# A change to a kernel

A Trainium2 kernel in raw Bass. Each change is traced through the code before it is run; then its result is given, and at the end why.

## The inputs

From the reference program:

~~~python
kernel_name = 'mk_seq_postln_d1_jaxref_r8_1b7d3c'
_drawn_inputs = setup_inputs
def setup_inputs(seed: int=0):
    np.random.seed(seed)
    _w = jnp.asarray
    def _L0_attn_setup():
        import jax, jax.numpy as jnp
        import numpy as np
        H, P, N, DM = (32, 64, 64, 128)
        DI = H * P
        TH = H * (N // 2)
        DPROJ = 2 * DI + 2 * N + H + TH + H
        def _rms(x, w, eps=1e-05):
            return x * jax.lax.rsqrt(jnp.mean(x * x, -1, keepdims=True) + eps) * w
        key = jax.random.key(seed)
        ks = jax.random.split(key, 5)
        return {'u': jax.random.normal(ks[0], (2, 256, DM), jnp.float32), 'in_proj_w': jax.random.normal(ks[1], (DPROJ, DM), jnp.float32) * (1.0 / np.sqrt(DM)), 'dt_bias': jax.random.normal(ks[2], (H,), jnp.float32), 'A_log': jnp.log(jax.random.uniform(ks[3], (H,), jnp.float32, 1.0, 16.0)), 'D': jnp.ones((H,), jnp.float32), 'B_norm_w': jnp.ones((N,), jnp.float32), 'C_norm_w': jnp.ones((N,), jnp.float32), 'B_bias': jnp.ones((H, N), jnp.float32), 'C_bias': jnp.ones((H, N), jnp.float32), 'norm_w': jnp.ones((DI,), jnp.float32), 'out_proj_w': jax.random.normal(ks[4], (DM, DI), jnp.float32) * (1.0 / np.sqrt(DI))}
    _L0_attn_in = _L0_attn_setup()
    def _L0_ffn_setup():
        import jax, jax.numpy as jnp
        import numpy as np
        TOP_K = 2
        CAP_FACTOR = 1.25
        MIN_CAPACITY = 4
        key = jax.random.key(seed)
        k1, k2, k3, k4 = jax.random.split(key, 4)
        B, T, C, E = (8, 256, 128, 8)
        x = jax.random.normal(k1, (B, T, C), dtype=jnp.float32)
        w_g = jax.random.normal(k2, (E, C), dtype=jnp.float32) * 0.02
        c_fc = jax.random.normal(k3, (E, C, 4 * C), dtype=jnp.float32) * 0.02
        c_proj = jax.random.normal(k4, (E, 4 * C, C), dtype=jnp.float32) * 0.02
        return {'x': x, 'w_g': w_g, 'c_fc': c_fc, 'c_proj': c_proj}
    _L0_ffn_in = _L0_ffn_setup()
    _d = {'L0_attn_u': _L0_attn_in['u'], 'L0_attn_in_proj_w': _L0_attn_in['in_proj_w'], 'L0_attn_dt_bias': _L0_attn_in['dt_bias'], 'L0_attn_A_log': _L0_attn_in['A_log'], 'L0_attn_D': _L0_attn_in['D'], 'L0_attn_B_norm_w': _L0_attn_in['B_norm_w'], 'L0_attn_C_norm_w': _L0_attn_in['C_norm_w'], 'L0_attn_B_bias': _L0_attn_in['B_bias'], 'L0_attn_C_bias': _L0_attn_in['C_bias'], 'L0_attn_norm_w': _L0_attn_in['norm_w'], 'L0_attn_out_proj_w': _L0_attn_in['out_proj_w'], 'L0_ffn_w_g': _L0_ffn_in['w_g'], 'L0_ffn_c_fc': _L0_ffn_in['c_fc'], 'L0_ffn_c_proj': _L0_ffn_in['c_proj']}
    _x0 = _d['L0_attn_u']
    _d['L0_attn_u'] = jax.random.normal(jax.random.fold_in(jax.random.key(seed), 1), (8, 256, 128), dtype=_x0.dtype)
    del _x0
    return _d
def setup_inputs(seed=0):
    import zlib
    import numpy as np
    out = dict(_drawn_inputs(seed))
    spreads = {'L0_attn_D': (1.0, 0.6),
     'L0_attn_B_norm_w': (1.0, 0.6),
     'L0_attn_C_norm_w': (1.0, 0.6),
     'L0_attn_B_bias': (1.0, 0.6),
     'L0_attn_C_bias': (1.0, 0.6),
     'L0_attn_norm_w': (1.0, 0.2)}
    factors = {'L0_ffn_w_g': 3.229, 'L0_ffn_c_fc': 3.105, 'L0_ffn_c_proj': 2.85}
    for name, (base, spread) in spreads.items():
        noise = np.random.default_rng([zlib.crc32(name.encode()), seed]).standard_normal(out[name].shape)
        drawn = base * np.exp(spread * noise) if base else spread * noise
        out[name] = jnp.asarray(drawn.astype(out[name].dtype))
    for name, factor in factors.items():
        out[name] = (out[name] * factor).astype(out[name].dtype)
    return out
~~~

## The kernel

This version passes the check below. Parts that the changes do not touch are left out, as marked.

~~~python
from contextlib import ExitStack
import concourse.bass as bass
import numpy as np
from concourse import mybir
F32 = mybir.dt.float32
BF16 = mybir.dt.bfloat16
U32 = mybir.dt.uint32
ALU = mybir.AluOpType
ACT = mybir.ActivationFunctionType
AX = mybir.AxisListType
BATCH, L, DM = 8, 256, 128
H, P, N = 32, 64, 64
DI = H * P
NH = N // 2
TOK = BATCH * L
TP = 128
NT = TOK // TP
TB = L // TP
EXP, TOPK, FF = 8, 2, 4 * DM
CAP = max(4, int(1.25 * TOK * TOPK / EXP))
EPS = 1e-5
HALVES = 2
HU = H // HALVES
HQ = 128 // NH
PU = HU // 2
UNITS = BATCH * HALVES
DU = HU * P
W_S = L + TP
CR = 3 * HU
CN = 64
ROUND = float(1.5 * 2 ** 23)
TWO_PI = float(np.nextafter(np.float32(2 * np.pi), np.float32(0)))
HALF_PI = float(np.float32(np.pi / 2))
NEG = -1e30
def sbuf(nc, stack, name, shape, dt=F32):
    return stack.enter_context(nc.sbuf_tensor(name, shape, dt))
def semaphores(nc, stack, names):
    return {n: stack.enter_context(nc.semaphore(n)) for n in names.split()}
def setup_phase(nc, ins, keep, dram):
    CHUNKS = 4
    TC = TOK // CHUNKS
    st = ExitStack()
    with st:
# ... lines 44 to 78 left out
        ps = [st.enter_context(nc.psum_tensor(f"su_ps{i}", [128, 512], F32)) for i in range(6)]
        pb = [st.enter_context(nc.psum_tensor(f"su_pb{i}", [128, 1024], BF16)) for i in range(2)]
# ... lines 81 to 86 left out
        RW = 2 * N + 4 * H
# ... lines 88 to 125 left out
        def _(pool):
            done = [0]
            def alone(ins_):
                done[0] += 1
                ins_.then_inc(s["su_set"], 1)
                pool.wait_ge(s["su_set"], done[0])
            P_ = nc.gpsimd
# ... lines 133 to 137 left out
            alone(P_.memset(keep["LS"][0:64], 1.0))
            alone(P_.memset(keep["half_pi"][:], HALF_PI))
            pool.wait_ge(s["su_small"], 16 * 8)
            P_.tensor_tensor(bcp[0:N], bbT[0:N], bcT[0:N], ALU.mult).then_inc(s["su_bcp"], 1)
            pool.wait_ge(s["su_bcp"], 1)
            for i in range(2):
                alone(P_.memset(keep["rh"][i][0:64], 0.0))
            pool.wait_ge(s["su_wbias"], 16)
            for k in (1, 3):
                for q in (0, 64):
                    alone(P_.tensor_scalar(keep["bias"][q:q + NH, k, :], keep["bias"][q:q + NH, k, :], -1.0, None, ALU.mult))
            pool.wait_ge(s["su_sg"], 2)
            pool.wait_ge(s["su_ln"], 2)
            P_.tensor_tensor(gam[:], sg[:, :, 0, :], dt2[:, :, 0, :], ALU.mult).then_inc(s["su_gam"], 1)
            P_.tensor_tensor(sg[:, :, 1, :], sg[:, :, 1, :], dt2[:, :, 1, :], ALU.mult).then_inc(s["su_gam"], 1)
            pool.wait_ge(s["su_gam"], 2)
            P_.tensor_tensor(keep["w"][:], gam[:], sg[:, :, 1, :], ALU.add).then_inc(s["su_gam"], 1)
            pool.wait_ge(s["su_nb"], 2 * NT)
            P_.tensor_tensor(cb[:], nb[:, :, 0, :], nb[:, :, 1, :], ALU.mult).then_inc(s["su_cb"], 1)
            alone(P_.memset(keep["Cr"][0:64, :, 1, :], 0.0))
            alone(P_.memset(keep["Cr"][64:128, :, 0, :], 0.0))
            pool.wait_ge(s["su_wout"], 32)
            alone(P_.tensor_tensor(keep["w_out"][:], keep["w_out"][:], keep["norm_w"][:].unsqueeze(2).to_broadcast([128, DI // 128, DM]), ALU.mult))
            pool.wait_ge(s["su_gam"], 3)
        @blk.tensor
        def _(pe):
            pe.wait_ge(s["su_wsm"], 16)
            pe.wait_ge(s["su_set"], 1)
            pe.wait_ge(s["su_u0"], 16)
            for i in range(NT):
                p, half = divmod(i, 2)
                if (i + 1) * TP % TC == 0 and i < NT - 1:
                    pe.wait_ge(s[f"su_u{(i + 1) * TP // TC}"], 16)
                if p >= 4 and half == 0:
                    pe.wait_ge(s["su_raw_act" if p % 2 == 0 else "su_raw_dve"], (p - 4) // 2 + 1)
                o = ps[p % 4][:, half * RW:(half + 1) * RW]
                nc.tensor.matmul(o[:, 0:2 * N + 2 * H], uT[:, i * TP:(i + 1) * TP], wsm[:], start=True, stop=True)
                last = nc.tensor.matmul(o[:, 2 * N + 2 * H:RW], uT[:, i * TP + 1:(i + 1) * TP + 1], wsm[:, 2 * N:2 * N + 2 * H], start=True, stop=True)
                if half:
                    last.then_inc(s["su_raw_ps"], 1)
            pe.wait_ge(s["su_small"], 16 * 8)
            pe.wait_ge(s["su_bcp"], 1)
            pe.wait_ge(s["su_set"], 5)
            pe.wait_ge(s["su_raw_act"], 4)
            pe.wait_ge(s["su_raw_dve"], 4)
            nc.tensor.matmul(ps[5][:, 0:H], ones[:], bcp[:], start=True, stop=True).then_inc(s["su_kb_ps"], 1)
            pe.wait_ge(s["su_dA"], 2)
            nc.tensor.matmul(ps[4][:, 0:256], tri[:], dA[:, 0], start=True, stop=True)
            nc.tensor.matmul(ps[4][:, 256:512], tri[:], dA[:, 1], start=True, stop=False)
            nc.tensor.matmul(ps[4][:, 256:512], ones[:], dA[:, 0], start=False, stop=True).then_inc(s["su_cA_ps"], 1)
            pe.wait_ge(s["su_ident"], 16)
            for i in range(NT):
                pe.wait_ge(s["su_nb"], 2 * i + 2)
                last = nc.tensor.transpose(ps[i // 4][:, (i % 4) * 128:(i % 4 + 1) * 128], nb[:, i], keep["ident"][:])
                if i % 4 == 3:
                    last.then_inc(s["su_v_ps"], 1)
            pe.wait_ge(s["su_kb_ps"], 2)
            for i in range(NT):
                if i % 4 == 0:
                    pe.wait_ge(s["su_vT"], i // 4 + 1)
                last = nc.tensor.matmul(ps[5][:, i * H:(i + 1) * H], vT[:, i * TP:(i + 1) * TP], bcT[:], start=True, stop=True)
            last.then_inc(s["su_bc_ps"], 1)
            pe.wait_ge(s["su_identb"], 16)
            pe.wait_ge(s["su_cs"], 1)
            for i in range(8):
                if i >= 2:
                    pe.wait_ge(s["su_ct_dve" if i % 2 else "su_ct_act"], 2 * (i // 2))
                for q in range(4):
                    last = nc.tensor.transpose(pb[i % 2][:, q * 128:(q + 1) * 128], cs[:, 2 * i + q % 2, q // 2, :], keep["ident_b"][:])
                last.then_inc(s["su_ct_ps"], 1)
        def decay_rows(eng, copy, i, ready):
            eng.wait_ge(s["su_ct_ps"], i + 1)
            src = pb[i % 2][:, 0:512].rearrange("p (f t) -> p f t", f=2)
            copy(cT[:, :, i * 256:(i + 1) * 256], src[0:64]).then_inc(ready, 1)
            copy(keep["LS"][64:128, :, i * 256:(i + 1) * 256], src[64:128]).then_inc(ready, 1)
        @blk.scalar
        def _(act):
            A = nc.scalar
            def ones_of_heads(i):
                A.activation(keep["rh"][i][64:128], keep["hot"][64:128].unsqueeze(2).to_broadcast([64, HU, L]), ACT.Copy).then_inc(s["su_ones"], 1)
            act.wait_ge(s["su_hot"], 16)
            ones_of_heads(0)
            for p in range(0, NT // 2, 2):
                act.wait_ge(s["su_raw_ps"], p + 1)
                A.activation(raw[:, 2 * p:2 * p + 2, :].rearrange("p a c -> p (a c)"), ps[p % 4][:], ACT.Copy).then_inc(s["su_raw_act"], 1)
            act.wait_ge(s["su_raw_act"], 4)
            act.wait_ge(s["su_raw_dve"], 4)
            A.activation(sq[:].rearrange("p t k n -> p t (k n)"), raw[:, :, BC], ACT.Square).then_inc(s["su_sq"], 1)
            A.activation(sg[:, :, 0, :], raw[:, :, LAM], ACT.Sigmoid).then_inc(s["su_sg"], 1)
            A.activation(sg[:, :, 1, :], raw[:, :, LAM1], ACT.Sigmoid, scale=-1.0).then_inc(s["su_sg"], 1)
            act.wait_ge(s["su_x2"], 2)
            A.activation(ab2[:], x2[:], ACT.Abs).then_inc(s["su_abs"], 1)
            act.wait_ge(s["su_abs"], 1)
            act.wait_ge(s["su_small"], 16 * 8)
            A.activation(expa[:], alog[:], ACT.Exp).then_inc(s["su_expa"], 1)
            A.activation(ab2[:], ab2[:], ACT.Exp, scale=-1.0).then_inc(s["su_ex"], 1)
            act.wait_ge(s["su_ex"], 1)
            A.activation(ab2[:], ab2[:], ACT.Ln, bias=1.0).then_inc(s["su_ln"], 1)
            act.wait_ge(s["su_ms"], 1)
            A.activation(rs[:], nt[:], ACT.Sqrt).then_inc(s["su_rs"], 1)
            act.wait_ge(s["su_scan"], BATCH)
            A.activation(cum[:], cum[:], ACT.Copy, scale=float(1 / (2 * np.pi))).then_inc(s["su_cum"], 1)
            ones_of_heads(1)
            for q in range(4):
                t = slice(q * 512, (q + 1) * 512)
                act.wait_ge(s["su_v_ps"], q + 1)
                A.activation(vT[:, t], ps[q][:], ACT.Copy).then_inc(s["su_vT"], 1)
                A.activation(vN[:, t], ps[q][:], ACT.Copy, scale=-1.0).then_inc(s["su_vN"], 1)
            for i in range(0, 8, 2):
                decay_rows(act, lambda o, i_: A.activation(o, i_, ACT.Copy), i, s["su_ct_act"])
        @blk.vector
        def _(dve):
            chain = [0]
            def link(ins_):
                chain[0] += 1
                ins_.then_inc(s["su_dve"], 1)
                dve.wait_ge(s["su_dve"], chain[0])
            V = nc.vector
            dve.wait_ge(s["su_set"], 2)
            for c in range(CHUNKS):
                dve.wait_ge(s[f"su_u{c}"], 16)
                for b in range(c * BATCH // CHUNKS, (c + 1) * BATCH // CHUNKS):
                    V.tensor_tensor_scan(cum[:, b * L:(b + 1) * L], uni[:], uT[:, b * L:(b + 1) * L], 0.0, ALU.mult, ALU.add).then_inc(s["su_scan"], 1)
            for p in range(1, NT // 2, 2):
                dve.wait_ge(s["su_raw_ps"], p + 1)
                V.tensor_copy(raw[:, 2 * p:2 * p + 2, :].rearrange("p a c -> p (a c)"), ps[p % 4][:]).then_inc(s["su_raw_dve"], 1)
            dve.wait_ge(s["su_raw_dve"], 4)
            dve.wait_ge(s["su_raw_act"], 4)
            dve.wait_ge(s["su_small"], 16 * 8)
            for k, c in enumerate((DT, DT1)):
                V.tensor_tensor(x2[:, :, k, :], raw[:, :, c], dtb[:].unsqueeze(1).to_broadcast([128, NT, H]), ALU.add).then_inc(s["su_x2"], 1)
            dve.wait_ge(s["su_kb_ps"], 1)
            V.tensor_copy(kbc[:], ps[5][:, 0:H]).then_inc(s["su_kb_ps"], 1)
            dve.wait_ge(s["su_sq"], 1)
            link(V.tensor_reduce(ss[:], sq[:], AX.X, ALU.add))
            link(V.tensor_scalar(ms[:], ss[:], 1.0 / N, EPS, ALU.mult, ALU.add))
            V.reciprocal(nt[:], ms[:]).then_inc(s["su_ms"], 1)
            dve.wait_ge(s["su_ln"], 1)
            dve.wait_ge(s["su_x2"], 2)
            V.scalar_tensor_tensor(dt2[:], x2[:], 0.0, ab2[:], ALU.max, ALU.add).then_inc(s["su_ln"], 1)
            dve.wait_ge(s["su_ln"], 2)
            dve.wait_ge(s["su_expa"], 1)
            for a in range(2):
                V.scalar_tensor_tensor(dA[:, a], dt2[:, :, 0, :].rearrange("p (b a) h -> p b a h", a=2)[:, :, a, :],
                                       -1.0, expa[:].unsqueeze(1).to_broadcast([128, BATCH, H]), ALU.mult, ALU.mult).then_inc(s["su_dA"], 1)
            dve.wait_ge(s["su_rs"], 1)
            link(V.tensor_tensor(nt[:], rs[:], rs[:], ALU.mult))
            link(V.tensor_tensor(nt[:], nt[:], ms[:], ALU.mult))
            link(V.tensor_scalar(nt[:], nt[:], -0.5, 1.5, ALU.mult, ALU.add))
            link(V.tensor_tensor(rs[:], rs[:], nt[:], ALU.mult))
            for i in range(NT):
                for k in range(2):
                    V.scalar_tensor_tensor(nb[:, i, k, :], raw[:, i, k * N:(k + 1) * N], rs[:, i, k:k + 1], nw[:, k, :], ALU.mult, ALU.mult).then_inc(s["su_nb"], 1)
            dve.wait_ge(s["su_cA_ps"], 1)
            dve.wait_ge(s["su_set"], 4)
            re = rem[:].rearrange("p a b f h -> p a b (f h)")
            csv = cs[:].rearrange("p (b a) f c -> p a b f c", a=2)
            ca = ps[4][:].rearrange("p (a b h) -> p a b h", a=2, h=H)
            def part(k, a):
                return csv[:, a, :, :, k * HU:(k + 1) * HU]
            def heads(x, a):
                return x[:, a].rearrange("p b (f h) -> p b f h", f=HALVES)
            for k in range(3):
                for a in range(2):
                    n = V.tensor_copy(part(k, a), heads(ca if k == 0 else re, a))
                    if a:
                        link(n)
                    else:
                        chain[0] += 1
                        n.then_inc(s["su_dve"], 1)
                if k == 2:
                    break
                for a in range(2):
                    n = V.tensor_tensor(heads(re, a), heads(ca if k == 0 else re, a), part(k, a), ALU.subtract)
                    if a:
                        link(n)
                    else:
                        chain[0] += 1
                        n.then_inc(s["su_dve"], 1)
            V.tensor_scalar(cs[:, :, :, CN:CN + CR], cs[:, :, :, 0:CR], -1.0, None, ALU.mult).then_inc(s["su_cs"], 1)
            dve.wait_ge(s["su_cb"], 1)
            link(V.tensor_reduce(bcd[:], cb[:], AX.X, ALU.add))
            dve.wait_ge(s["su_bc_ps"], 1)
            dve.wait_ge(s["su_kb_ps"], 2)
            dve.wait_ge(s["su_gam"], 1)
            own = keep["own"]
            tokens = [128, NT, H]
            link(V.tensor_tensor(own[:], ps[5][:].rearrange("p (t h) -> p t h", h=H), bcd[:].unsqueeze(2).to_broadcast(tokens), ALU.add))
            decay_rows(dve, V.tensor_copy, 1, s["su_ct_dve"])
            link(V.tensor_tensor(own[:], own[:], kbc[:].unsqueeze(1).to_broadcast(tokens), ALU.add))
            decay_rows(dve, V.tensor_copy, 3, s["su_ct_dve"])
            link(V.tensor_tensor(own[:], own[:], gam[:], ALU.mult))
            decay_rows(dve, V.tensor_copy, 5, s["su_ct_dve"])
            link(V.tensor_tensor(own[:], own[:], dsk[:].unsqueeze(1).to_broadcast(tokens), ALU.add))
            decay_rows(dve, V.tensor_copy, 7, s["su_ct_dve"])
def attention_phase(nc, ins, keep, dram):
    AHEAD = 7
    RING = AHEAD + 1
    FIRST = 4
    TURNED = 4
    EARLY = 8
    ROTATED = 3
    ANGLES = HU - 3
    EXPS = [[] for _ in range(HU)]
    for i in range(HU):
        EXPS[FIRST + i * (HU - FIRST) // HU].append(AHEAD + i)
    ROTATE = [[] for _ in range(HU)]
    for i in range(HU):
        ROTATE[TURNED + i * (HU - TURNED) // HU].append(divmod(i, 2))
    TURN = {2 * j + 5: j for j in range(PU - 2)}
    st = ExitStack()
    with st:
        ub, cb_ = keep["u0"], keep["cum0"]
        v = sbuf(nc, st, "at_v", [128, 4, L])
        rh, Cr = keep["rh"], keep["Cr"]
        sc = sbuf(nc, st, "at_sc", [128, 2, 2, 2, L])
        sc2 = sbuf(nc, st, "at_sc2", [128, 4, 2, 2, L])
        tmp = sbuf(nc, st, "at_tmp", [128, 2, 4, L])
        Br = sbuf(nc, st, "at_B", [128, PU, L])
        ex = sbuf(nc, st, "at_ex", [128, RING, W_S])
        G = sbuf(nc, st, "at_G", [128, 2, W_S])
        xw = sbuf(nc, st, "at_xw", [128, 2, TB, DU])
        xo = sbuf(nc, st, "at_xo", [128, 2, TB, DU])
        sz = sbuf(nc, st, "at_sz", [128, 2, TB, DU])
        yz = sbuf(nc, st, "at_yz", [128, TB, DU])
        yT = sbuf(nc, st, "at_yT", [128, PU, L])
        junk = sbuf(nc, st, "at_junk", [128, DU // 2], BF16)
        pp, pc, pe_ = ([st.enter_context(nc.psum_tensor(f"at_{n}{i}", [128, 512], F32)) for i in range(2)] for n in ("pp", "pc", "pe"))
        py = st.enter_context(nc.psum_tensor("at_py", [128, 512], F32))
        pt = st.enter_context(nc.psum_tensor("at_pt", [128, 512], F32))
        s = semaphores(nc, st, "c_low u_in cum_in v_in rh_early rh_late rh_in0 rh_in1 th_ps z_ps x_ps dup0 dup1 dup2 dup3 whole_ok r_ok abs_ok sc_ok zc_ok silu_ok "
                               "xw_ok xs_ok xo_ok rope_ok b_ok c_ok e_ps e_ok c_ps g_ok y_ps y1_ok y2_ok t_ps t_ok sq_ok o_ps o_ok")
        blk = st.enter_context(nc.Block())
        w_theta, w_x, w_z, w_out = keep["w_theta"], keep["w_x"], keep["w_z"], keep["w_out"]
        bias, mask, identb, ident, LS = keep["bias"], keep["mask"], keep["ident_b"], keep["ident"], keep["LS"]
        def slots(eng, slot):
            slot(0, 0, 0, 0, 1)
            with eng.Fori(1, BATCH - 1) as b:
                slot(2 * b - 1, 1, b - 1, b, b)
                slot(2 * b, 0, b, b, b + 1)
            slot(UNITS - 3, 1, BATCH - 2, BATCH - 1, BATCH - 1)
            slot(UNITS - 2, 0, BATCH - 1, BATCH - 1, None)
            slot(UNITS - 1, 1, BATCH - 1, None, None)
        @blk.sync
        def _(sp):
            def load_sums(b):
                sp.dma_start(cb_[:], dram["cum"][:, bass.ds(b * L, L)]).then_inc(s["cum_in"], 16)
            def load_u(b):
                sp.dma_start(ub[:], ins["uT"][:, bass.ds(b * L, L)]).then_inc(s["u_in"], 16)
            def load_rows(b):
                for d in range(2):
                    sp.dma_start(v[d * N:(d + 1) * N], dram["v"][:, :, bass.ds(b * L, L)].rearrange("k r t -> r k t")).then_inc(s["v_in"], 16)
            def load_decays(par, b, heads, arrived):
                for h in heads:
                    sp.dma_start(rh[par][h:CR:HU, h, :], dram["cT"][par, h:CR:HU, bass.ds(b * L, L)]).then_inc(s[arrived], 16)
            def duplicate(a, g):
                sp.wait_ge(s["sc_ok"], 4 * a + 2 * g + 2)
                if isinstance(a, int) and a == 1:
                    sp.wait_ge(s["rope_ok"], 4 * g + 4)
                for c in range(2):
                    for k in range(2):
                        p = (2 * c + k) * NH
                        for half in range(2):
                            sp.dma_start(sc2[k * 2 * NH + half * NH:k * 2 * NH + (half + 1) * NH, 2 * g + c], sc[p:p + NH, g]).then_inc(s[f"dup{2 * g + c}"], 16)
            def slot(n, par, bn, ba, bc):
                if ba is None:
                    return
                duplicate(n + 1, 0)
                if not first(n):
                    sp.wait_ge(s["e_ps"], HU * n)
                load_decays(1 - par, ba, range(HU), f"rh_in{1 - par}")
                duplicate(n + 1, 1)
                if par == 0 and bc is not None:
                    sp.wait_ge(s["th_ps"], 2 * (n + 2))
                    load_sums(bn + 1)
                    sp.wait_ge(s["z_ps"], 4 * (n + 2))
                    load_u(bn + 1)
                    sp.wait_ge(s["rope_ok"], PU * (n + 2))
                    load_rows(bn + 1)
            load_rows(0)
            load_decays(0, 0, range(EARLY), "rh_early")
            duplicate(0, 0)
            duplicate(0, 1)
            load_decays(0, 0, range(EARLY, HU), "rh_late")
            slots(sp, slot)
        @blk.tensor
        def _(pe):
            def angles(a, par, b, g):
                if g == 0 and not first(b):
                    pe.wait_ge(s["cum_in"], 16 * b)
                if not first(a):
                    pe.wait_ge(s["zc_ok"], 4 * a + g - 1)
                for k in range(2):
                    j = par * HU // HQ + 2 * g + k
                    last = nc.tensor.matmul(pp[g][:, k * L:(k + 1) * L], w_theta[:, j * 128:(j + 1) * 128], cb_[:],
                                            start=True, stop=True)
                last.then_inc(s["th_ps"], 1)
            def project(a, par, b, q, w_, ready, done, before):
                tt, c = divmod(q, 2)
                if q < 2:
                    pe.wait_ge(s[before], 2 * a + q + 1 if before == "r_ok" else 4 * a + q + 3)
                else:
                    pe.wait_ge(s[done], 4 * a + q - 1)
                if done == "xs_ok" and q == 0 and not first(b):
                    pe.wait_ge(s["u_in"], 16 * b)
                o = par * DU + c * 512
                nc.tensor.matmul(pp[q % 2][:], ub[:, tt * TP:(tt + 1) * TP], w_[:, o:o + 512], start=True, stop=True).then_inc(s[ready], 1)
            def decay(n, par, b, h):
                if first(n):
                    if h in (0, EARLY):
                        pe.wait_ge(s["rh_late" if h else "rh_early"], 16 * (HU - EARLY if h else EARLY))
                elif h == 0:
                    pe.wait_ge(s[f"rh_in{par}"], 16 * HU * (b + par))
                if not (first(n) and h < 2):
                    pe.wait_ge(s["e_ok"], HU * n + h - 1)
                e = pe_[h % 2]
                nc.tensor.matmul(e[:, 0:L], LS[:, par, bass.ds(b * L, TP)], rh[par][:, h, :], start=True, stop=False)
                nc.tensor.matmul(e[:, 0:TP], identb[:], mask[:], start=False, stop=True)
                nc.tensor.matmul(e[:, L:W_S], LS[:, par, bass.ds(b * L + TP, TP)], rh[par][:, h, TP:L], start=True, stop=False)
                nc.tensor.matmul(e[:, L:W_S], identb[:], mask[:], start=False, stop=True).then_inc(s["e_ps"], 1)
            def scores(n, h):
                j, k = divmod(h, 2)
                if k == 0:
                    pe.wait_ge(s["c_ok"], PU * n + j + 1)
                if not (first(n) and h < 2):
                    pe.wait_ge(s["g_ok"], HU * n + h - 1)
                c = pc[h % 2]
                nc.tensor.matmul(c[:, 0:L], Br[:, j, 0:TP], Cr[:, j, k, :], start=True, stop=True)
                nc.tensor.matmul(c[:, L:W_S], Br[:, j, TP:L], Cr[:, j, k, TP:L], start=True, stop=True).then_inc(s["c_ps"], 1)
            def output(n, par, h):
                j, k = divmod(h, 2)
                if h == 0:
                    pe.wait_ge(s["xw_ok"], 4 * n + 4)
                pe.wait_ge(s["g_ok"], HU * n + h + 1)
                if k == 0 and not (first(n) and j == 0):
                    pe.wait_ge(s["y1_ok"], PU * n + j)
                y = py[:, 0:L].rearrange("p (a c) -> p a c", a=TB)[:, :, k * P:(k + 1) * P]
                g = G[:, h % 2]
                c = slice(h * P, (h + 1) * P)
                nc.tensor.matmul(y[:, 0], g[:, 0:TP], xw[:, par, 0, c], start=True, stop=True)
                nc.tensor.matmul(y[:, 1], g[:, TP:L], xw[:, par, 0, c], start=True, stop=False)
                nc.tensor.matmul(y[:, 1], g[:, L:W_S], xw[:, par, 1, c], start=False, stop=True).then_inc(s["y_ps"], 1)
            def turn(n, j):
                pe.wait_ge(s["y2_ok"], PU * n + j + 1)
                if j > 0:
                    pe.wait_ge(s["t_ok"], PU * n + j)
                elif not first(n):
                    pe.wait_ge(s["o_ok"], n)
                for tt in range(TB):
                    last = nc.tensor.transpose(pt[:, tt * TP:(tt + 1) * TP], yz[:, tt, j * 128:(j + 1) * 128], ident[:])
                last.then_inc(s["t_ps"], 1)
            def project_out(n, par):
                pe.wait_ge(s["t_ok"], PU * n + PU)
                for k in range(PU):
                    last = nc.tensor.matmul(pt[:, 0:L], w_out[:, par * PU + k, :], yT[:, k, :], start=(k == 0), stop=(k == PU - 1))
                last.then_inc(s["o_ps"], 1)
            def slot(n, par, bn, ba, bc):
                a, pa = n + 1, 1 - par
                for h in range(HU):
                    scores(n, h)
                    if h >= 1:
                        output(n, par, h - 1)
                    elif not first(n):
                        output(n - 1, pa, HU - 1)
                    if ANGLES <= h < ANGLES + 2 and bc is not None:
                        angles(n + 2, par, bc, h - ANGLES)
                    if not first(n):
                        if h in (1, 2):
                            turn(n - 1, PU - 3 + h)
                        if h == 4:
                            project_out(n - 1, pa)
                    if h in TURN:
                        turn(n, TURN[h])
                    for i in EXPS[h]:
                        if i < HU:
                            decay(n, par, bn, i)
                        elif ba is not None:
                            decay(a, pa, ba, i - HU)
                    if ba is not None:
                        if 5 <= h < 9:
                            project(a, pa, ba, h - 5, w_x, "x_ps", "xs_ok", "r_ok")
                        elif 9 <= h < 13:
                            project(a, pa, ba, h - 9, w_z, "z_ps", "zc_ok", "xs_ok")
            for g in range(2):
                angles(0, 0, 0, g)
            for q in range(4):
                project(0, 0, 0, q, w_x, "x_ps", "xs_ok", "r_ok")
            for q in range(4):
                project(0, 0, 0, q, w_z, "z_ps", "zc_ok", "xs_ok")
            angles(1, 1, 0, 0)
            angles(1, 1, 0, 1)
            for h in range(AHEAD):
                decay(0, 0, 0, h)
            slots(pe, slot)
            n = UNITS - 1
            output(n, 1, HU - 1)
            turn(n, PU - 2)
            turn(n, PU - 1)
            project_out(n, 1)
        @blk.scalar
        def _(act):
            def angles(a, g):
                act.wait_ge(s["r_ok"], 2 * a + g + 1)
                if not (isinstance(a, int) and a < 2):
                    act.wait_ge(s["rope_ok"], PU * (a - 1) + 4 * g + 4)
                sine, cosine = sc[:, g, 0], sc[:, g, 1]
                nc.scalar.activation(cosine, sine, ACT.Abs).then_inc(s["abs_ok"], 1)
                act.wait_ge(s["abs_ok"], 2 * a + g + 1)
                nc.scalar.activation(sine, sine, ACT.Sin, scale=-TWO_PI).then_inc(s["sc_ok"], 1)
                nc.scalar.activation(cosine, cosine, ACT.Sin, scale=-TWO_PI, bias=keep["half_pi"][:, 0:1]).then_inc(s["sc_ok"], 1)
            def keep_x(a, pa, q):
                tt, c = divmod(q, 2)
                act.wait_ge(s["x_ps"], 4 * a + q + 1)
                if q == 0 and not first(a) and not (isinstance(a, int) and a == 1):
                    act.wait_ge(s["y1_ok"], PU * (a - 1))
                nc.scalar.activation(xo[:, pa, tt, c * 512:(c + 1) * 512], pp[q % 2][:], ACT.Copy).then_inc(s["xs_ok"], 1)
            def keep_z(a, pa, q):
                tt, c = divmod(q, 2)
                act.wait_ge(s["z_ps"], 4 * a + q + 1)
                if q == 0 and not first(a) and not (isinstance(a, int) and a == 1):
                    act.wait_ge(s["y2_ok"], PU * (a - 1))
                nc.scalar.activation(sz[:, pa, tt, c * 512:(c + 1) * 512], pp[q % 2][:], ACT.Copy).then_inc(s["zc_ok"], 1)
            def silu(n, par):
                act.wait_ge(s["zc_ok"], 4 * n + 4)
                for tt in range(TB):
                    nc.scalar.activation(sz[:, par, tt, :], sz[:, par, tt, :], ACT.Silu).then_inc(s["silu_ok"], 1)
            def decay(n, h):
                act.wait_ge(s["e_ps"], HU * n + h + 1)
                if not (first(n) and h < RING):
                    act.wait_ge(s["g_ok"], HU * n + h + 1 - RING)
                nc.scalar.activation(ex[:, h % RING], pe_[h % 2][:, 0:W_S], ACT.Exp).then_inc(s["e_ok"], 1)
            def turn(n, j):
                act.wait_ge(s["t_ps"], PU * n + j + 1)
                if j == 0 and not first(n):
                    act.wait_ge(s["o_ps"], n)
                nc.scalar.activation(yT[:, j, :], pt[:, 0:L], ACT.Copy).then_inc(s["t_ok"], 1)
            def squares(n, f):
                act.wait_ge(s["y2_ok"], PU * n + PU // 2 * (f + 1))
                for tt in range(TB):
                    if f or tt or not first(n):
                        act.wait_ge(s["sq_ok"], 2 * TB * n + TB * f + tt)
                    nc.scalar.activation(junk[:], yz[:, tt, f * 512:(f + 1) * 512], ACT.Square,
                                         accum_out=keep["ssq"][:, bass.ds(2 * TB * n + TB * f + tt, 1)]).then_inc(s["sq_ok"], 1)
# ... lines 581 to 623 left out
            def scale_x(a, pa, b, q):
                tt, c = divmod(q, 2)
                x3 = xo[:, pa, tt, c * 512:(c + 1) * 512].rearrange("p (h e) -> p h e", e=P)
                xw3 = xw[:, pa, tt, c * 512:(c + 1) * 512].rearrange("p (h e) -> p h e", e=P)
                w8, own8 = (keep[k][:, bass.ds(TB * b + tt, 1), pa * HU + c * 8:pa * HU + c * 8 + 8].rearrange("p o h -> p (o h)")
                            .unsqueeze(2).to_broadcast([128, 8, P]) for k in ("w", "own"))
                pool.wait_ge(s["xs_ok"], 4 * a + q + 1)
                if q == 0 and not first(a) and not (isinstance(a, int) and a == 1):
                    pool.wait_ge(s["y_ps"], HU * (a - 1))
                nc.gpsimd.tensor_tensor(xw3, x3, w8, ALU.mult).then_inc(s["xw_ok"], 1)
                nc.gpsimd.tensor_tensor(x3, x3, own8, ALU.mult).then_inc(s["xo_ok"], 1)
            def rotate(a, j):
                t = tmp[:, j % 2]
                pool.wait_ge(s["rope_ok"], PU * a + j + 1)
                if not first(a):
                    pool.wait_ge(s["c_ps"], HU * (a - 1) + 2 * j + 2)
                if not first(a):
                    nc.gpsimd.tensor_tensor(Br[:, j, :], t[:, 0], t[:, 1], ALU.add).then_inc(s["b_ok"], 1)
                pool.wait_ge(s["b_ok"], PU * a + j + 1)
                nc.gpsimd.tensor_tensor(Cr[0:64, j, 0, :], t[0:64, 2], t[0:64, 3], ALU.add).then_inc(s["c_low"], 1)
                pool.wait_ge(s["c_low"], PU * a + j + 1)
                nc.gpsimd.tensor_tensor(Cr[64:128, j, 1, :], t[64:128, 2], t[64:128, 3], ALU.add).then_inc(s["c_ok"], 1)
                pool.wait_ge(s["c_ok"], PU * a + j + 1)
            def unit(a, pa, b):
                for j in range(PU):
                    if first(a) and j < 2:
                        scale_x(0, 0, 0, 2 * j)
                        scale_x(0, 0, 0, 2 * j + 1)
                    rotate(a, j)
                    if first(a):
                        continue
                    if 1 <= j < 5:
                        scale_x(a, pa, b, j - 1)
            def slot(n, par, bn, ba, bc):
                if ba is not None:
                    unit(n + 1, 1 - par, ba)
# ... lines 660 to 662 left out
        def _(dve):
            V = nc.vector
            def fold(a, g):
                dve.wait_ge(s["th_ps"], 2 * a + g + 1)
                turns = sc[:, g, 0].rearrange("p t l -> p (t l)")
                if not first(a):
                    for c in range(2):
                        dve.wait_ge(s[f"dup{2 * g + c}"], 64 * a)
                V.tensor_scalar(turns, pp[g][:], ROUND, None, ALU.add).then_inc(s["whole_ok"], 1)
                dve.wait_ge(s["whole_ok"], 2 * a + g + 1)
                V.scalar_tensor_tensor(turns, turns, ROUND, pp[g][:], ALU.subtract, ALU.subtract).then_inc(s["r_ok"], 1)
            def rotate(a, pa, b, j, which):
                J = pa * PU + j
# ... lines 676 to 686 left out
            def rotate_first(j):
                rotate(0, 0, 0, j, 0)
                rotate(0, 0, 0, j, 1)
                dve.wait_ge(s["rope_ok"], j + 1)
                V.tensor_tensor(Br[:, j, :], tmp[:, j % 2, 0], tmp[:, j % 2, 1], ALU.add).then_inc(s["b_ok"], 1)
            def weigh(n, h):
                dve.wait_ge(s["e_ok"], HU * n + h + 1)
                dve.wait_ge(s["c_ps"], HU * n + h + 1)
                if not (first(n) and h < 2):
                    dve.wait_ge(s["y_ps"], HU * n + h - 1)
                V.tensor_tensor(G[:, h % 2], pc[h % 2][:, 0:W_S], ex[:, h % RING], ALU.mult).then_inc(s["g_ok"], 1)
            def gate(n, par, j, parts=(0, 1)):
                if 0 in parts:
                    add_own(n, par, j)
                if 1 in parts:
                    c = slice(j * 128, (j + 1) * 128)
                    dve.wait_ge(s["y1_ok"], PU * n + j + 1)
                    dve.wait_ge(s["silu_ok"], TB * n + TB)
                    V.tensor_tensor(yz[:, :, c], yz[:, :, c], sz[:, par, :, c], ALU.mult).then_inc(s["y2_ok"], 1)
            def add_own(n, par, j):
                c = slice(j * 128, (j + 1) * 128)
                dve.wait_ge(s["y_ps"], HU * n + 2 * j + 2)
                if j == 0:
                    dve.wait_ge(s["xo_ok"], 4 * n + 4)
                    if not first(n):
                        dve.wait_ge(s["t_ps"], PU * n)
                        dve.wait_ge(s["sq_ok"], 2 * TB * n - TB)
                if j == PU // 2 and not first(n):
                    dve.wait_ge(s["sq_ok"], 2 * TB * n)
                V.tensor_tensor(yz[:, :, c], py[:, 0:L].rearrange("p (a c) -> p a c", a=TB), xo[:, par, :, c], ALU.add).then_inc(s["y1_ok"], 1)
            def collect(n, par, b):
                dve.wait_ge(s["o_ps"], n + 1)
                att = keep["att"][:, bass.ds(b * L, L)]
                if par == 0:
                    V.tensor_copy(att, pt[:, 0:L]).then_inc(s["o_ok"], 1)
                else:
                    dve.wait_ge(s["o_ok"], n)
                    V.tensor_tensor(att, pt[:, 0:L], att, ALU.add).then_inc(s["o_ok"], 1)
            def slot(n, par, bn, ba, bc):
                a, pa = n + 1, 1 - par
                for h in range(HU):
# ... lines 728 to 735 left out
                    if h == 3:
                        gate(n, par, 0, (1,))
                    if first(n) and ROTATED + h < PU:
                        rotate_first(ROTATED + h)
                    if ba is not None:
                        for j, which in ROTATE[h]:
# ... lines 742 to 744 left out
            for g in range(2):
                fold(0, g)
            for j in range(ROTATED):
                rotate_first(j)
            fold(1, 0)
# ... lines 750 to 754 left out
def first(n):
    return isinstance(n, int) and n == 0
def moe_phase(nc, ins, keep, dram, out):
    KF = FF // 128
    CT = CAP // 128
    G = [(0, (CT + 1) // 2), ((CT + 1) // 2, CT)]
    WG = (G[0][1] - G[0][0]) * 128
    QT = 4
    NQ = EXP * CT
    NK = TOPK * NT
    assert CAP % 128 == 0 and WG <= 512 and TOPK * TOK == 4096
    st = ExitStack()
    with st:
# ... lines 768 to 819 left out
        pu = [st.enter_context(nc.psum_tensor(f"mo_pu{i}", [128, 512], F32)) for i in range(4)]
        pd = [st.enter_context(nc.psum_tensor(f"mo_pd{i}", [128, 4, DM], F32)) for i in range(2)]
        px = [st.enter_context(nc.psum_tensor(f"mo_px{i}", [128, 512], F32)) for i in range(2)]
# ... lines 823 to 837 left out
            def load_weights(e, k):
                sp.dma_start(w1[:, k], ins["c_fc"][bass.ds(e, 1)].rearrange("o c f -> (o c) f")).then_inc(s[f"w_in{k}"], 16)
                sp.dma_start(w2[:, k], ins["c_proj"][bass.ds(e, 1)].rearrange("o (k p) c -> p (o k) c", p=128)).then_inc(s[f"w_in{k}"], 16)
# ... lines 841 to 871 left out
            def gather(e):
                for g in range(2):
                    for t in range(*G[g]):
                        i = e * CT + t
                        nc.gpsimd.indirect_dma_start(xs[:, e % 2, t, :], None, x1d[:, :], bass.IndirectOffsetOnAxis(ap=fetch[:, i:i + 1], axis=0),
                                                     bounds_check=TOK - 1, oob_is_err=False).then_inc(s[f"xs_in{e % 2}{g}"], 16)
            def scatter(e):
                for g in range(2):
                    pool.wait_ge(s["ys_ok"], 2 * e + g + 1)
                    for t in range(*G[g]):
                        i = e * CT + t
                        nc.gpsimd.indirect_dma_start(back[:, :], bass.IndirectOffsetOnAxis(ap=send[:, i:i + 1], axis=0), ys[:, e % 2, t, :], None,
                                                     bounds_check=TOPK * TOK - 1, oob_is_err=False).then_inc(s[f"y_out{e % 2}"], 16)
# ... lines 885 to 897 left out
            def router(q):
                pe.wait_ge(s["m_xt"], q + 1)
                pe.wait_ge(s["m_in"], 16 * 7)
                for i in range(4 * q, 4 * q + 4):
                    last = nc.tensor.matmul(px[0][:, i * EXP:(i + 1) * EXP], x1T[:, i * 128:(i + 1) * 128], wg[:], start=True, stop=True)
                if q == 3:
                    last.then_inc(s["m_lg_ps"], 1)
# ... lines 905 to 927 left out
            def turn(e, k, g, start):
                i = 2 * e + g
                nt = G[g][1] - G[g][0]
                pe.wait_ge(s[f"xs_in{k}{g}"], 16 * nt if start else 8 * nt * (e - k) + 16 * nt)
                if not start:
                    pe.wait_ge(s["xt_ok"], i - 1)
                for t in range(*G[g]):
                    c = (t - G[g][0]) * 128
                    last = nc.tensor.transpose(px[g][:, c:c + 128], xs[:, k, t, :], keep["ident"][:])
                last.then_inc(s["tr_ps"], 1)
            def up(e, k, g, start):
                i = 2 * e + g
                w = (G[g][1] - G[g][0]) * 128
                if g == 0:
                    pe.wait_ge(s[f"w_in{k}"], 32 if start else 16 * (e - k) + 32)
                pe.wait_ge(s["xt_ok"], i + 1)
                for f in range(KF):
                    if not start:
                        pe.wait_ge(s["relu_ok"], KF * (i - 1) + f + 1)
                    nc.tensor.matmul(pu[f][:, 0:w], w1[:, k, f * 128:(f + 1) * 128], xsT[:, g, 0:w], start=True, stop=True).then_inc(s["up_ps"], 1)
            def down(e, k, g, start):
                i = 2 * e + g
                if not start:
                    pe.wait_ge(s["ys_ok"], i - 1)
                pe.wait_ge(s["h_ok"], KF * (i + 1))
                for t in range(G[g][1] - G[g][0]):
                    for f in range(KF):
                        last = nc.tensor.matmul(pd[g][:, t, :], hh[:, g, f, t * 128:(t + 1) * 128], w2[:, k, f, :],
                                                start=(f == 0), stop=(f == KF - 1))
                last.then_inc(s["dn_ps"], 1)
            def pair(h, end):
                start = isinstance(h, int) and h == 0
                for k in range(2):
                    for g in range(2):
                        if not (end and k == 1):
                            turn(2 * h + k + 1, 1 - k, g, False)
                        if not (end and k == 1 and g == 1):
                            up(2 * h + k + g, (k + g) % 2, 1 - g, False)
                        down(2 * h + k, k, g, start and k == 0)
# ... lines 967 to 987 left out
            def root(q):
                c = slice(QT * q, QT * (q + 1))
                act.wait_ge(s["m_ms"], q + 1)
                nc.scalar.activation(rs[:, c], t1[:, c], ACT.Sqrt).then_inc(s["m_rs"], 1)
            def turned(q):
                act.wait_ge(s["m_xt_ps"], q + 1)
                nc.scalar.activation(x1T[:, q * 512:(q + 1) * 512], pu[q][:], ACT.Copy).then_inc(s["m_xt"], 1)
# ... lines 995 to 1004 left out
            def relus(e, g, start):
                i = 2 * e + g
                w = (G[g][1] - G[g][0]) * 128
                for f in range(KF):
                    act.wait_ge(s["up_ps"], KF * i + f + 1)
                    if not (start and f < 2):
                        act.wait_ge(s["h_ok"], KF * i + f - 1)
                    nc.scalar.activation(hr[:, f % 2, 0:w], pu[f][:, 0:w], ACT.Relu).then_inc(s["relu_ok"], 1)
            def leave(e, k, g):
                act.wait_ge(s["dn_ps"], 2 * e + g + 1)
                if g == 0 and not (isinstance(e, int) and e < 2):
                    act.wait_ge(s[f"y_out{k}"], 8 * CT * (e - k))
                nc.scalar.activation(ys[:, k, G[g][0]:G[g][1], :], pd[g][:, 0:G[g][1] - G[g][0], :], ACT.Copy).then_inc(s["ys_ok"], 1)
            def pair(h, end):
                for k in range(2):
                    for g in range(2):
                        if not (end and k == 1 and g == 1):
                            relus(2 * h + k + g, 1 - g, False)
                        leave(2 * h + k, k, g)
# ... lines 1024 to 1032 left out
            def last_root(q):
                c = slice(QT * q, QT * (q + 1))
                act.wait_ge(s["m_var"], q + 1)
                nc.scalar.activation(rs[:, c], t1[:, c], ACT.Sqrt).then_inc(s["m_std"], 1)
# ... lines 1037 to 1043 left out
        def _(dve):
            V = nc.vector
            chain = [0]
            def link(ins_):
                chain[0] += 1
                ins_.then_inc(s["m_dve"], 1)
                dve.wait_ge(s["m_dve"], chain[0])
            def newton(r, c):
                link(V.tensor_tensor(t1[:, c], r[:, c], r[:, c], ALU.mult))
                link(V.tensor_tensor(t1[:, c], t1[:, c], tot[:, c], ALU.mult))
                link(V.tensor_scalar(t1[:, c], t1[:, c], -0.5, 1.5, ALU.mult, ALU.add))
                link(V.tensor_tensor(r[:, c], r[:, c], t1[:, c], ALU.mult))
            def run_of(instructions):
                for n in instructions:
                    chain[0] += 1
                    n.then_inc(s["m_dve"], 1)
                dve.wait_ge(s["m_dve"], chain[0])
            def moments(x, lo, hi, ready):
                run_of(V.bn_stats(bs[:, i, :], x(i)) for i in range(lo, hi))
                run_of(V.bn_aggr(mv[:, i, :], bs[:, i, :]) for i in range(lo, hi))
                link(V.tensor_scalar(tot[:, lo:hi], mv[:, lo:hi, 1], EPS, None, ALU.add))
                V.reciprocal(t1[:, lo:hi], tot[:, lo:hi]).then_inc(ready, 1)
            def shift(lo, hi, ready):
                V.scalar_tensor_tensor(nm[:, lo:hi], mv[:, lo:hi, 0], -1.0, rs[:, lo:hi], ALU.mult, ALU.mult).then_inc(ready, 1)
# ... lines 1068 to 1073 left out
            def residual(q):
                dve.wait_ge(s["m_at_ps"], q + 1)
                dve.wait_ge(s[f"m_u{q}"], 16)
                run_of(V.scalar_tensor_tensor(xc[:, i, :], pu[q][:, (i % 4) * 128:(i % 4 + 1) * 128], rr[:, i:i + 1], u[:, i, :], ALU.mult, ALU.add)
                       for i in range(4 * q, 4 * q + 4))
                moments(lambda i: xc[:, i, :], 4 * q, 4 * q + 4, s["m_ms"])
            def norm(q):
                dve.wait_ge(s["m_rs"], q + 1)
                newton(rs, slice(4 * q, 4 * q + 4))
                shift(4 * q, 4 * q + 4, s["m_stat"])
# ... lines 1084 to 1141 left out
            def take(e, g, start):
                i = 2 * e + g
                w = (G[g][1] - G[g][0]) * 128
                dve.wait_ge(s["tr_ps"], i + 1)
                if not start:
                    dve.wait_ge(s["up_ps"], KF * (i - 1))
                V.tensor_copy(xsT[:, g, 0:w], px[g][:, 0:w]).then_inc(s["xt_ok"], 1)
            def squares(e, g, start):
                i = 2 * e + g
                w = (G[g][1] - G[g][0]) * 128
                if not start:
                    dve.wait_ge(s["dn_ps"], i - 1)
                for f in range(KF):
                    dve.wait_ge(s["relu_ok"], KF * i + f + 1)
                    V.tensor_tensor(hh[:, g, f, 0:w], hr[:, f % 2, 0:w], hr[:, f % 2, 0:w], ALU.mult).then_inc(s["h_ok"], 1)
            def pair(h, end):
                start = isinstance(h, int) and h == 0
                for k in range(2):
                    for g in range(2):
                        if not (end and k == 1):
                            take(2 * h + k + 1, g, False)
                        if not (end and k == 1 and g == 1):
                            squares(2 * h + k + g, 1 - g, start and k == 0 and g == 0)
# ... lines 1165 to 1171 left out
            def summed(q):
                lo = QT * q
                dve.wait_ge(s["m_sum_ps"], q + 1)
                moments(lambda i: pu[q][:, (i - lo) * DM:(i - lo + 1) * DM], lo, lo + QT, s["m_var"])
            def last_norm(q):
                dve.wait_ge(s["m_std"], q + 1)
                newton(rs, slice(QT * q, QT * (q + 1)))
                shift(QT * q, QT * (q + 1), s["m_norm"])
# ... lines 1180 to 1182 left out
def build(nc, ins, out):
    st = ExitStack()
    with st:
# ... lines 1186 to 1201 left out
        dram = {
            "cum": nc.dram_tensor("scratch_cum", [128, TOK], F32, kind="Internal").ap(),
            "cT": nc.dram_tensor("scratch_cT", [HALVES, CR, TOK], BF16, kind="Internal").ap(),
            "x1": nc.dram_tensor("scratch_x1", [TOK, DM], F32, kind="Internal").ap(),
            "back": nc.dram_tensor("scratch_back", [TOPK * TOK, DM], F32, kind="Internal").ap(),
            "v": nc.dram_tensor("scratch_v", [4, N, TOK], F32, kind="Internal").ap(),
# ... lines 1208 to 1218 left out
def kernel(L0_attn_u, L0_attn_in_proj_w, L0_attn_dt_bias, L0_attn_A_log, L0_attn_D, L0_attn_B_norm_w, L0_attn_C_norm_w,
# ... lines 1220 to 1223 left out
    def lay(a):
        return np.ascontiguousarray(a)
# ... lines 1226 to 1231 left out
    def bias_rows(a):
        a = np.asarray(a)
        straight = a.reshape(H // 2, 2 * N).T
        first, second = a[:, :NH], a[:, NH:]
        swapped = np.concatenate([second, first], 1).reshape(H // 2, 2 * N).T
        return straight, swapped
# ... lines 1238 to 1267 left out
    ins = {k: nc.dram_tensor(f"in_{k}", a.shape, mybir.dt.from_np(a.dtype), kind="ExternalInput").ap() for k, a in arrays.items()}
    out = nc.dram_tensor("out", [TOK, DM], F32, kind="ExternalOutput").ap()
# ... lines 1270 to 1273 left out
~~~

## The check

Each version is built for the chip and then run in the instruction-level simulator with its race detector on. The run must end, and the outputs must be finite and agree with the reference within bounds. A version can fail by a data race, a semaphore race, a deadlock, NaN or inf, wrong values, a read of memory that it has not written, or a refusal by the build. The simulator fills memory that was never written with NaN and refuses most reads of bytes that still belong to an earlier tile.

## Change 1, to the kernel above

~~~diff
--- before.py
+++ after.py
@@ -336,7 +336,7 @@
     FIRST = 4
     TURNED = 4
     EARLY = 8
-    ROTATED = 3
+    ROTATED = 2
     ANGLES = HU - 3
     EXPS = [[] for _ in range(HU)]
     for i in range(HU):
~~~

### Trace

1. The diff has one hunk: `ROTATED` goes from 3 to 2. It sets the prologue loop `for j in range(ROTATED): rotate_first(j)` and the slot test `first(n) and ROTATED + h < PU`. Touched are `tmp`, `Br`, `sc2` and the semaphores `rope_ok`, `b_ok`, `c_ok`. No shape, bank or allocation changes.

2. Constants: H=32, HALVES=2, so HU=16 and PU=8. Before, the prologue ran j=0,1,2 and slot 0 ran j=3..7 at h=0..4. After, the prologue runs j=0,1 and slot 0 runs j=2..7 at h=0..5. Each j from 0 to 7 still runs exactly once.

3. Do the scores starve? `scores(0, h)` waits `c_ok >= h//2 + 1`, which needs `rotate_first(h//2)`. First trip, h=0: j=0 is in the prologue. Middle trip, h=4: j=2 is issued at h=0. For h=14, j=7 is issued at h=5. Each producer is issued well before the vector engine's `weigh` for that head, so no cycle arises here.

4. What else shares the vector queue at h=4 and h=5? `ROTATE[TURNED + i * 12 // 16]` with i=0,1 gives h=4 the entries (0,0),(0,1). i=2 gives 5+0=5, entry (1,0); i=3 gives 6, entry (1,1). These are turns of unit a=1, placed after the `rotate_first` line in the same trip.
 Before: h=4 issued `rotate_first(7)`, then unit 1's j=0.
 After: h=4 issues `rotate_first(6)`, then unit 1's j=0 in both halves; h=5 issues `rotate_first(7)`, then unit 1's (1,0).
 So unit 1's first pair now precedes unit 0's last.

5. How does `rope_ok` count? The body of `rotate` is left out in part. Printed waits fix the scheme: `rotate_first(j)` waits `j + 1`, pool waits `PU * a + j + 1`, sync waits `PU * (n + 2)`. That is one increment per finished pair j, in unit order. After `rotate_first(6)` the value is 7. Unit 1's j=0, both halves complete, makes it 8. `rotate_first(7)` makes it 9.

6. Does `dve.wait_ge(s["rope_ok"], j + 1)` still guard the `Br` sum for j=7? It waits for 8, already reached from unit 1's j=0. The sum reads `tmp[:, 1, 0]` and `tmp[:, 1, 1]`, just written by `rotate(0, 0, 0, 7, 0)` on the same engine. Nothing waits for their completion. The Trainium skill's VectorE page says the drain does not make a same-engine read after write safe without a semaphore. The read of `tmp` is therefore unordered with its writer. This follows on every schedule, because the queue order is fixed.

7. Does another consumer rely on 8? `duplicate(1, 1)` on sync waits `sc_ok >= 8` and `rope_ok >= 4 * 1 + 4 = 8`, then DMAs into `sc2[..., 2]` and `sc2[..., 3]`. Those are group 1, which unit 0's j=4..7 uses by the split the wait `4 * g + 4` expresses. The value 8 now arrives before `rotate_first(7)` is even issued, so the DMA can overwrite the angles it reads. That is a second unordered pair, a DMA write against a vector read.

8. Pool `rotate(0, 7)` waits `rope_ok >= 8`, now met early. It then waits `b_ok >= 8`, given only by the j=7 `Br` sum, before reading `t[..., 2]` and `t[..., 3]`. That sum follows the writes in the queue. This place now rests on the `b_ok` wait alone.

9. Can the new order hang first? Unit 1's j=0 writes `tmp` half 0, last used by unit 0's j=6. A reuse wait for that half would be `c_ok >= 7`, which pool supplies from `rope_ok >= 7` and `b_ok >= 7`, both reached after `rotate_first(6)`. The actual wait is in left-out lines; a count of 8 there would close a cycle, but two-deep indexing `j % 2` points to 7. Its angles need `duplicate(1, 0)`, waiting `rope_ok >= 4`, already reached.

10. Later counts realign: after j=7 the value is 9, and pool's unit 1 j=0 waits 9. The printed entry for unit 1's j=1 comes later. Damage stays around unit 0's j=7.

11. Ranking: the unguarded `tmp` read in step 6 is certain on every schedule, and the `sc2` overwrite in step 7 comes with it. A hang depends on an unseen wait that the indexing argues against. Wrong values would only be a consequence. The forecast is that the race detector stops on unordered accesses around `rotate_first(7)`.

Verdict before the run: it fails with a data race (chance of passing: 4 in 100).

### Result

The version failed with a data race.

~~~text
RaceCondition: Single-core race (core 0)
READ(at_tmp) without proper synchronization with prior op WRITE(at_tmp) which is DVE instruction #139, but this READ is only synchronized with DVE instructions through #137.
Prior Instruction I-4385 : DVE TensorScalarPtr wait:S[c_ok]>=6 out=[dt.float32@at_tmp_set+1024:[[2048, 128], [1, 256]]] in=[dt.float32@at_v_set:[[1024, 128], [1, 256]], dt.float32@bias_set+7:[[64, 128], [1, 1]], dt.float32@at_sc2_set+3840:[[4096, 128], [1, 256]]] op0=AluOpType.add reverse0=False op1=AluOpType.mult reverse1=False apply_transpose=False is_tensor_scalar_addr=False is_scalar_tensor_tensor=True is_tensor_tensor_scan=False negate_second_output=False 
Current Instruction I-4390 : DVE TensorTensor wait:S[rope_ok]>=8 out=[dt.float32@at_B_set+1792:[[2048, 128], [1, 256]]] in=[dt.float32@at_tmp_set+1024:[[2048, 128], [1, 256]], dt.float32@at_tmp_set+1280:[[2048, 128], [1, 256]]] op=AluOpType.add  update:S[b_ok]++1
~~~

## Trying a fix

Steps 5 and 6 found this. The message's READ, I-4390 with `rope_ok` >= 8, is their j=7 `Br` sum; its WRITE is `tmp` half 1 at +1024. The repair must issue all unit-0 pairs before unit 1; `TURNED = 5` restores that, also ordering step 7.

~~~diff
--- before.py
+++ after.py
@@ -335,5 +335,5 @@
     RING = AHEAD + 1
     FIRST = 4
-    TURNED = 4
+    TURNED = 5
     EARLY = 8
     ROTATED = 2
~~~

`rotate_first(7)` runs at h=5, and unit 1's first entries now follow it in that trip, so `rope_ok` 8 again means all of unit 0. Later units' entries move by at most one trip; the fourth pair still ends at h=9 and the eighth at h=15, so the waits in `angles` see the same trips. The remaining risk is a hidden wait in the vector slot that depends on the old placement, which looks small. Chance of passing: 88 in 100.

The patched version passed the check.

The run confirms that the order from `TURNED = 5` is enough; the patched version was not run on a chip. The patch cures the fault and keeps `ROTATED = 2`. "Must" is too strong: separate counts for the two units could also do. For every unit after unit 0, seven of the sixteen `ROTATE` entries come a trip later. Nothing printed ties `TURNED` to `ROTATED`; an assert that `TURNED >= PU - 1 - ROTATED` would.

## Why change 1 failed

The rule comes from the message and from a skill page: VectorE's drain does not make a same-engine read after write safe without a semaphore. Before the change `rotate_first(7)` came ahead of `ROTATE[4]` in the same trip, so the wait counted its own pair. That page also measured that one intervening VectorE op removes the staleness, and `rotate(0, 0, 0, 7, 1)`, whose body is left out, is called between this pair, so harm on a chip is unclear (not run).

The trace in hindsight. The forecast was right, by the reported cause. Steps 4 to 6 decided it. Two steps claim too much. Step 7 says 8 arrives "before `rotate_first(7)` is even issued"; queue order shows only that 8 does not depend on it. Step 11 says the `sc2` overwrite "comes with it", but `duplicate(1, 1)` also needs `sc_ok` 8, hence `fold(1, 1)`, whose place is left out; that race is likely, not run. The patched version lacks it as far as `rope_ok` goes, since 8 again means unit 0's j=7. Step 4 writes "5+0=5" for i=2 where its formula gives 4+1; the trip is right. Steps 5 and 9 leaned on the left-out `rotate` body. The message's `c_ok` wait of 6 for j=7 fits step 9's 7 for the next pair.

To carry over. When a change reorders the work that raises a cumulative semaphore, list its increments in queue order, and check that each wait still cannot pass before the increment it is meant to confirm, unless something else orders that pair.
